# A change to a kernel

A Trainium2 kernel in raw Bass. Each change is traced through the code before it is run; then its result is given, and at the end why.

## The inputs

The reference program's inputs, by name, type and shape:

~~~text
L0_attn_hidden_states: float32 [4, 512, 512]
L0_attn_wq: float32 [512, 512]
L0_attn_bq: float32 [512]
L0_attn_wk: float32 [512, 512]
L0_attn_bk: float32 [512]
L0_attn_wv: float32 [512, 512]
L0_attn_bv: float32 [512]
L0_attn_wl: float32 [512, 512]
L0_attn_bl: float32 [512]
L0_ffn_w1: float32 [1376, 512]
L0_ffn_w2: float32 [1376, 512]
L0_ffn_w3: float32 [512, 1376]
~~~

## The kernel

This version passes the check below. Parts that the changes do not touch are left out, as marked.

~~~python
from contextlib import ExitStack
import numpy as np
import concourse.bass as bass
from concourse import mybir
F32 = mybir.dt.float32
F32R = mybir.dt.float32r
BF16 = mybir.dt.bfloat16
ALU = mybir.AluOpType
ACT = mybir.ActivationFunctionType
AX = mybir.AxisListType
P = 128
NF4 = np.array([-1.0, -0.6961928009986877, -0.5250730514526367, -0.39491748809814453,
                -0.28444138169288635, -0.18477343022823334, -0.09105003625154495, 0.0,
                0.07958029955625534, 0.16093020141124725, 0.24611230194568634,
                0.33791524171829224, 0.44070982933044434, 0.5626170039176941,
                0.7229568362236023, 1.0], dtype=np.float32)
BOUNDS = (NF4[:-1] + NF4[1:]) * np.float32(0.5)
LEVELS = len(BOUNDS)
QBLOCK = 64
EPS = 1e-5
TINY = 1.2e-38
STEEP = float(2.0 ** 64)
def level_bound(i):
    b = BOUNDS[i]
    return float(b if NF4[i + 1] > 0 else np.nextafter(b, np.float32(2.0), dtype=np.float32))
def layer_kernel(nc, x, wq, bq, wk, bk, wv, bv, w1, w2, w3, out):
    B, S, E = x.shape
    T = B * S
    KC = E // P
    H, D = 32, 16
    HID = w1.shape[0]
    NJ = -(-HID // P)
    HLAST = HID - (NJ - 1) * P
    Q4 = 4
    BK, TB = 512, 256
    NBK, NHB = T // BK, T // TB
    TI, GI = TB // Q4, 16
    NG = TI // GI
    GG = NHB * NG
    DV = D + 1
    MV = Q4 * DV
    VS = TI + 4
    J2, TN = 2, TI // 2
    KS = TN + 4
    GROUPS = [range(0, 4), range(4, 8), range(8, 10), range(10, NJ)]
    NJG = 4
    ORDER = [(g, b if g % 2 == 0 else NBK - 1 - b) for g in range(len(GROUPS)) for b in range(NBK)]
    NBL = len(ORDER)
    LAST_G = NBL - NBK
    STEPS = [(n, j) for n in range(NBL) for j in GROUPS[ORDER[n][0]]]
    NS = len(STEPS)
    LAST_STEP = [max(s for s in range(NS) if STEPS[s][0] == n) for n in range(NBL)]
    FIRST_STEP = [min(s for s in range(NS) if STEPS[s][0] == n) for n in range(NBL)]
    FIRST_OF = [FIRST_STEP[NBK * g] for g in range(len(GROUPS))]
    LOADS = [n for n in range(NBL) if n < NBK or ORDER[n][1] not in (ORDER[n - 1][1], ORDER[n - 2][1], ORDER[n - 3][1])]
    DRAIN_AT = {}
    for n in range(1, NBL):
        DRAIN_AT.setdefault(FIRST_STEP[n] + 1, []).append(n - 1)
    DRAIN_AT.setdefault(NS, []).append(NBL - 1)
    def rows_of(j):
        return HLAST if j == NJ - 1 else P
    UNITS = []
    for g, js in enumerate(GROUPS):
        first = len(js) if g == 0 else 1
        UNITS += [("w", g, j) for j in js[:first]] + [("t", g, t) for t in range(2)] + [("w", g, j) for j in js[first:]]
    NU = len(UNITS)
    NU0 = len(GROUPS[0]) + 2
    def pairs(g):
        js, out = list(GROUPS[g]), []
        while js:
            n = 2 if len(js) > 1 and rows_of(js[1]) == P else 1
            out.append(js[:n])
            js = js[n:]
        return out
    def turns_of(u):
        kind, g, _ = UNITS[u]
        return [("f", u, s) for s in range(2 if kind == "w" else len(pairs(g)))]
    def valid(g):
        return min(HID, P * (GROUPS[g][-1] + 1)) - P * GROUPS[g][0]
    def even_width(g):
        return -(-valid(g) // QBLOCK) * QBLOCK
    def odd_width(g):
        return -(-(valid(g) + QBLOCK // 2) // QBLOCK) * QBLOCK
    def width(u):
        kind, g, _ = UNITS[u]
        return 2 * E if kind == "w" else even_width(g) + odd_width(g)
    def parts_of(u):
        kind, _, j = UNITS[u]
        return rows_of(j) if kind == "w" else P
    WMAX = max(width(u) for u in range(NU))
    NBMAX = WMAX // QBLOCK
    NY = 3
    NQK, NV, NCT = 5, 4, 3
    xf = x.rearrange("b s e -> (b s) e")
    of = out.rearrange("b s e -> (b s) e")
    w3_pairs = w3.rearrange("(r two) h -> r (two h)", two=2)
    qk_d = nc.dram_tensor("queries_keys", [2, NBK, E, BK], F32, kind="Internal").ap()
    v_d = nc.dram_tensor("v_blocks", [NHB, E, TB], F32, kind="Internal").ap()
    dq_d = nc.dram_tensor("dequantised", [NU, P, WMAX], F32, kind="Internal").ap()
    x1_d = nc.dram_tensor("x1_parts", [NBK, P, 2, KC, BK], F32, kind="Internal").ap()
    FIRST_LOADS = {3 * KC * (NBK - 1) + at: what for at, what in ((-7, "keys 0"), (-5, "values 0"), (-3, "keys 1"),
                                                                  (1, "queries 0"), (3, "queries 1"))}
    VALUES_FREE = 3 * KC * NBK - KC
    LV_P = [0, 0, 0, 1, 2, 2, 2, 1, 2, 2, 2, 2] + [2, 2, 1, 2, 2, 1, 2, 2, 1, 2, 1, 2] * (NBK - 1)
    LV_P[-3:] = [1, 0, 0]
    LV_A = [2, 1] * (GG // 2)
    for b in range(NBK - 1):
        LV_A[8 * b + 11:8 * b + 14] = [1, 1, 1]
    LV_T = (2, 3)
    LV_F = [(1, 2)] * 2 + [(1, 1)] * 2 + [(1, 0), (1, 2)] + [(2, 3)] * 20 + [(2, 2)] * 13
    LV_F += [(0, 0)] * (NS - len(LV_F))
    TURNS = [("w", 0, c) for c in range(KC)] + [("x", 0, c) for c in range(KC)]
    P_TURNS = {}
    for b in range(NBK):
        if b == 0:
            for c in range(KC):
                P_TURNS.setdefault(c, []).append(("w", 1, c))
                P_TURNS.setdefault(KC + c, []).append(("w", 2, c))
        if b + 1 < NBK:
            for c in range(KC):
                P_TURNS.setdefault(3 * KC * b + 2 * KC - 1 + c, []).append(("x", b + 1, c))
    for tau in range(3 * KC * NBK):
        TURNS += P_TURNS.get(tau, [])
    NPT = len(TURNS)
    HEADS = [range(0, 7), range(7, 14), range(14, 21), range(21, 28), range(28, 32)]
    CT_AT, XT_AT, MOMENTS_AT, NORM_AT = {}, {}, {}, {}
    for b in range(NBK - 1):
        for k in range(len(HEADS)):
            CT_AT.setdefault(8 * b + 11 + k // 2, []).append(("ct", b, k))
        MOMENTS_AT[8 * b + 13] = b
        NORM_AT[8 * b + 14] = b
        for c in range(KC):
            XT_AT.setdefault(8 * b + 15 + c // 2, []).append(("xt", b, c))
    BACK_AT, CONTEXT_AT = {}, {}
    LATE = {8 * b + 8 + k: 8 * b + 14 + k // 2 for b in range(NBK - 1) for k in range(4)}
    for G in range(GG):
        CONTEXT_AT.setdefault(max(G + 4, LATE.get(G, 0)), []).append(G)
        BACK_AT.setdefault(G + 4 if G % 8 == 2 and G > 8 else G + 3, []).append(G)
    for G in range(GG + 1):
        TURNS += CT_AT.get(G, []) + XT_AT.get(G, [])
    T_UNITS = [u for u in range(NU0) if UNITS[u][0] == "t"]
    W_UNITS = [u for u in range(NU0) if UNITS[u][0] == "w"]
    TAIL_1 = [("f", u, s) for u in (W_UNITS[0], T_UNITS[0]) for s in range(2)]
    TAIL_2 = [("f", u, s) for u in (T_UNITS[1], W_UNITS[1]) for s in range(2)]
    TURNS += TAIL_1 + TAIL_2
    CT_LAST = [("ct", NBK - 1, k) for k in range(len(HEADS))]
    XT_LAST = [("xt", NBK - 1, c) for c in range(KC)]
    F_TURNS = {0: [("f", W_UNITS[2], 0), ("f", W_UNITS[2], 1)], 1: [("f", W_UNITS[3], 0), ("f", W_UNITS[3], 1)],
               2: CT_LAST[:2], 3: CT_LAST[2:4], 4: CT_LAST[4:], 6: XT_LAST[:2], 7: XT_LAST[2:]}
    MOMENTS_F, NORM_F = 4, 5
    BEFORE_F = len(LV_P) + len(LV_A) + 1
    done = 0
    finished = []
    for at, n in enumerate(LV_P + LV_A + [sum(p) for p in [LV_T] + LV_F]):
        done += n
        while len(finished) < NU and done >= LEVELS * (len(finished) + 1):
            finished.append(at - BEFORE_F)
    assert len(finished) == NU and finished[NU0 - 1] < -5
    RELOAD_AT = {}
    at = 8
    for u in range(NU0, NU):
        kind, g, _ = UNITS[u]
        back = finished[u] + 1
        if g == 1:
            back = max(back, 9 if kind == "t" else 5)
        else:
            back = max(back, FIRST_OF[g - 1] + 1)
        at = max(at, back + 1)
        if len(F_TURNS.get(at, [])) >= 2:
            at += 1
        F_TURNS.setdefault(at, []).extend(turns_of(u))
        RELOAD_AT.setdefault(back, []).append(u)
        assert at <= FIRST_OF[g] + (1 if kind == "t" else UNITS[u][2] - GROUPS[g][0] - 1), (u, UNITS[u], at)
    for s in range(NS):
        TURNS += F_TURNS.get(s, [])
    TURN = {key: n for n, key in enumerate(TURNS)}
    TAIL_S = (TAIL_1 + TAIL_2)[2:6]
    def bank_of(n):
        if n < NPT:
            return n % 4
        if TURNS[n] in TAIL_S:
            return 2 + TAIL_S.index(TURNS[n]) % 2
        return n % 2
    EARLIER = {key: max((m for m in range(n) if bank_of(m) == bank_of(n)), default=-1) for key, n in TURN.items()}
    HIGH = {key: n for n, key in enumerate(k for k in TURNS if k[0] != "ct")}
    LOW_A = {key: n for n, key in enumerate(k for s in range(8, NS) if s - 1 not in FIRST_OF
                                       for k in F_TURNS.get(s, []) if k[0] == "f")}
    LOW_V = {key: n for n, key in enumerate(k for k in TURNS if k not in LOW_A)}
    with ExitStack() as both, ExitStack() as proj, ExitStack() as att:
        def sb(name, shape, dt, stack=both):
            return stack.enter_context(nc.sbuf_tensor(name, shape, dt))
        def sem(name):
            return both.enter_context(nc.semaphore(name))
        def bank(name, n):
            return both.enter_context(nc.psum_tensor(name, [P, n, 512], F32))
        ident = sb("ident", [P, P], F32)
        bias = sb("bias", [P, 3, KC], F32)
        bound_b = sb("bound_b", [P, LEVELS], F32)
# ... lines 199 to 202 left out
        rstd = sb("rstd", [P, Q4], F32)
        nmr = sb("nmr", [P, Q4], F32)
        crec = sb("crec", [P, 2, 7 * Q4], F32)
        smax = sb("smax", [P, 2, GI], F32)
        nf_max = sb("nf_max", [P, 2, NBMAX], F32)
        nf_den = sb("nf_den", [P, NBMAX], F32)
        nf_rec = sb("nf_rec", [P, NBMAX], F32)
        part = sb("part", [P, T // P, E], F32)
        nf_w = sb("nf_w", [P, 2, WMAX], F32)
        nf_acc = sb("nf_acc", [P, 2, WMAX], F32)
        nf_y = sb("nf_y", [P, NY, WMAX], F32)
        x_hl_0 = sb("x_hl_0", [P, 2, KC, BK], F32R, proj)
        wst = sb("wst", [P, 2, KC, E], F32, proj)
        room = sb("room", [P, 2 * J2 * H * KS - 2 * KC * E + MV * VS], F32, proj)
        w_hl = [sb(f"w_hl{i}", [P, 2, KC, E], F32R, proj) for i in range(3)]
        x_hl_1 = sb("x_hl_1", [P, 2, KC, BK], F32R, proj)
        x_hl = (x_hl_0, x_hl_1)
        qk_p = sb("qk_p", [P, NQK, BK], F32, proj)
        v_t = sb("v_t", [P, NV, BK], F32, proj)
        proj.close()
        q_st = [sb(f"q_st{i}", [P, H, KS], F32, att) for i in range(2)]
        prob = sb("prob", [P, 2, GI, H], F32, att)
        beside = sb("beside", [P, 2 * KC * E - 2 * H * KS - 2 * GI * H], F32, att)
        k_st = [sb(f"k_st{i}", [P, J2, H, KS], F32, att) for i in range(2)]
        v_bd_0 = sb("v_bd_0", [P, MV, VS], F32, att)
        v_bd_1 = sb("v_bd_1", [P, MV, VS], F32, att)
        probT = sb("probT", [P, 2, GI, H], F32, att)
        ctx = sb("ctx", [MV, H, P], F32, att)
        ctmp = sb("ctmp", [P, NCT, 4 * MV], F32, att)
        y_tmp = sb("y_tmp", [P, 7 * Q4 * D], F32, att)
        x1_st = sb("x1_st", [P, 2, 2, BK], F32R, att)
        v_bd = (v_bd_0, v_bd_1)
        att.close()
        x1_hl1 = sb("x1_hl1", [P, 2, KC, BK], F32R)
        f1_ha = sb("f1_ha", [P, 2, KC, NJG * P], F32R)
        spare = sb("spare", [P, 2 * J2 * H * KS - 2 * KC * E], F32)
        x1_hl0 = sb("x1_hl0", [P, 2, KC, BK], F32R)
        hid_hl = sb("hid_hl", [P, 2, 2, BK], F32R)
        silu = sb("silu", [P, 2, BK], F32)
        f1_hb = sb("f1_hb", [P, 2, KC, NJG * P], F32R)
        f1_lb = sb("f1_lb", [P, 2, KC, NJG * P], F32R)
        f3_lb = sb("f3_lb", [P, NJG, E], F32R)
        f3_hb = sb("f3_hb", [P, NJG, E], F32R)
        f3_ha = sb("f3_ha", [P, NJG, E], F32R)
        f1_la = sb("f1_la", [P, 2, KC, NJG * P], F32R)
        f3_la = sb("f3_la", [P, NJG, E], F32R)
        minus_i = sb("minus_i", [P, P], F32R)
        x1_hl = (x1_hl0, x1_hl1)
        f1_a, f3_a, f1_b, f3_b = (f1_ha, f1_la), (f3_ha, f3_la), (f1_hb, f1_lb), (f3_hb, f3_lb)
        f1, f3 = (f1_a, f1_b), (f3_a, f3_b)
        ps_t = bank("ps_t", 2)
        ps_s = bank("ps_s", 2)
        ps_p = bank("ps_p", 4)
        s_ident = sem("s_ident")
        s_const = sem("s_const")
        s_vzero = [sem(f"s_vzero{i}") for i in range(2)]
        s_kzero = sem("s_kzero")
        s_x = [sem(f"s_xin{b}") for b in range(NBK)]
        s_w = [sem(f"s_win{i}") for i in range(3)]
        s_bias = sem("s_bias")
        s_tr = sem("s_tr")
        s_th = sem("s_th")
        s_tl = sem("s_tl")
        s_minus_i = sem("s_minus_i")
        s_rest = sem("s_rest")
        s_ta = sem("s_ta")
        s_proj = sem("s_proj")
        s_qh = sem("s_qh")
        s_vev = sem("s_vev")
        s_stq = [sem(f"s_stq{i}") for i in range(NQK)]
        s_stv = [sem(f"s_stv{i}") for i in range(NV)]
# ... lines 274 to 279 left out
        s_exp = sem("s_exp")
        s_probT = sem("s_probT")
        s_pv = sem("s_pv")
        s_evac = sem("s_evac")
        s_back = sem("s_back")
# ... lines 285 to 321 left out
        def low_done(eng, key):
            if key in LOW_A:
                eng.wait_ge(s_ta, LOW_A[key] + 1)
            else:
                eng.wait_ge(s_tl, LOW_V[key] + 1)
        def wait(eng, s, value):
            if value > 0:
                eng.wait_ge(s, value)
        def of_slot(n, slot, slots):
            return (n - slot + slots - 1) // slots
        def parts_stored(eng, tiles):
            for r in range(NQK):
                wait(eng, s_stq[r], 16 * of_slot(tiles, r, NQK))
        def values_stored(eng, tiles):
            for r in range(NV):
                wait(eng, s_stv[r], 16 * of_slot(tiles, r, NV))
        def x1_stored(eng, b):
            for r in range(2):
                eng.wait_ge(s_stx[r], 16 * 2 * (b + 1))
        def psum_free(eng, tau):
            b, k = divmod(tau, 3 * KC)
            if k < 2 * KC:
                eng.wait_ge(s_qh, 2 * KC * b + k + 1)
            else:
                eng.wait_ge(s_vev, KC * b + k - 2 * KC + 1)
        def down_over(eng, step):
            n = STEPS[step][0]
            if step == LAST_STEP[n]:
                eng.wait_ge(s_sum, Q4 * (n + 1))
            else:
                eng.wait_ge(s_down, step + 1 - n)
        def load_side(eng, i, hb, a):
            (q, j), (b, e) = divmod(a, J2), divmod(hb, 2)
            rows, t0 = slice(32 * q + D * j, 32 * q + D * j + D), TB * e + TI * q + TN * j
            home = q_st[hb % 2][rows, :, 0:TN] if i == 0 else k_st[hb % 2][rows, j, :, 0:TN]
            eng.dma_start(home, qk_d[i, b].rearrange("(d h) t -> d h t", h=H)[:, :, t0:t0 + TN]
                          ).then_inc((s_ldq, s_ldk)[i][hb % 2], 16)
        def load_queries(eng, hb, which=range(Q4 * J2)):
            for a in which:
                load_side(eng, 0, hb, a)
        def load_keys(eng, hb, which=range(Q4 * J2)):
            for a in which:
                load_side(eng, 1, hb, a)
        def load_w(eng, i, q):
            eng.dma_start(wst[32 * q:32 * q + 32, i % 2],
                          (wq, wk, wv)[i].rearrange("(h m q) e -> q h m e", m=KC, q=Q4)[q]).then_inc(s_w[i], 16)
        def load_x(eng, b, e):
            eng.dma_start(part[TI * e:TI * e + TI, cols(b)],
                          xf[BK * b + TB * e:BK * b + TB * e + TB, :].rearrange("(q i) f -> i q f", q=Q4)
                          ).then_inc(s_x[b], 16)
        def blocks(t):
            return t.rearrange("p (b k) -> p b k", k=QBLOCK)
        def turn_bank(key):
            n = bank_of(TURN[key])
            return (ps_t, ps_s)[n // 2][:, n % 2]
        def turn_shape(key):
# ... lines 378 to 384 left out
            js = pairs(g)[s]
            rows, n, at = rows_of(js[0]), len(js), js[0] - GROUPS[g][0]
            src = src.rearrange("h (j r p) -> h j r p", j=2, r=2)[0:rows, 0:n]
            dst = [t[0:rows, at:at + n, TB * k:TB * k + TB].rearrange("h j (p r) -> h j r p", r=2)
                   for t in f3[g % 2]]
            if n == 1:
                src, dst = src[:, 0], [d[:, 0] for d in dst]
            return src, dst
        def cols(b, e=None):
            return slice(Q4 * b, Q4 * b + Q4)
        block = both.enter_context(nc.Block())
        @block.sync
        def _(sp):
            loaded = [0]
            def load_unit():
# ... lines 400 to 405 left out
                if kind == "w":
                    for w in range(2):
                        sp.dma_start(nf_w[0:parts_of(u), u % 2, E * w:E * w + E],
                                     (w1, w2)[w][P * k:P * k + parts_of(u), :]).then_inc(s_nld[u % 2], 16)
                else:
                    rows = w3_pairs[P * k:P * k + P]
                    first, n, odd = P * GROUPS[g][0], even_width(g), odd_width(g)
# ... lines 413 to 415 left out
            def levels(n, state=[0]):
                state[0] += n
                while loaded[0] < NU and state[0] >= LEVELS * (loaded[0] - 1):
                    load_unit()
            def store_unit(u):
                sp.wait_ge(s_dq, u + 1)
                sp.dma_start(dq_d[u, 0:parts_of(u), 0:width(u)], nf_acc[0:parts_of(u), u % 2, 0:width(u)]
                             ).then_inc(s_dst[u % 2], 16)
            stored = [0]
            def store_units(slot):
                while stored[0] < NU and finished[stored[0]] < slot:
                    store_unit(stored[0])
                    stored[0] += 1
            def reload(u):
                kind, g, k = UNITS[u]
                sp.wait_ge(s_dst[u % 2], 16 * (u // 2 + 1))
                if g == 1 and kind == "t":
                    x1_stored(sp, NBK - 1)
                if g >= 2:
                    sp.wait_ge(s_sum, Q4 * NBK * (g - 1))
                if kind == "w":
                    at = P * (k - GROUPS[g][0])
                    for w in range(2):
                        sp.dma_start(f1[g % 2][1][0:parts_of(u), w, :, at:at + P].bitcast(F32),
                                     dq_d[u, 0:parts_of(u), E * w:E * w + E].rearrange("p (c k) -> p c k", c=KC)
                                     ).then_inc(s_rld[u], 16)
                else:
                    for r, first in enumerate((0, even_width(g) + QBLOCK // 2)):
                        home = f3[g % 2][1][:, :, TB * k + P * r:TB * k + P * r + P].bitcast(F32)
                        whole = valid(g) // P
                        if whole:
                            sp.dma_start(home[:, 0:whole], dq_d[u, :, first:first + P * whole].rearrange(
                                "p (j h) -> p j h", h=P)).then_inc(s_rld[u], 16)
                        if valid(g) % P:
                            sp.dma_start(home[:, whole, 0:valid(g) % P],
                                         dq_d[u, :, first + P * whole:first + valid(g)]).then_inc(s_rld[u], 16)
            def load_v(hb):
                for q in range(Q4):
                    sp.dma_start(v_bd[hb % 2][32 * q:32 * q + 32, DV * q:DV * q + D, 0:TI],
                                 v_d[hb].rearrange("(d t) s -> t d s", d=D)[:, :, TI * q:TI * q + TI]
                                 ).then_inc(s_ldv[hb % 2], 16)
            def store_x1(key):
                _, b, c = key
                low_done(sp, key)
                sp.dma_start(x1_d[b, :, :, c], x1_st[:, c % 2].bitcast(F32)).then_inc(s_stx[c % 2], 16)
            def load_x1(n):
                b = ORDER[n][1]
                if n == 0:
                    sp.wait_ge(s_pv, GG - NG)
                elif n == 1:
                    sp.wait_ge(s_probT, GG)
                else:
                    sp.wait_ge(s_up, LAST_STEP[max(k for k in range(n) if ORDER[k][1] == (b + 2) % NBK)] + 1)
                x1_stored(sp, b)
                sp.dma_start(x1_hl[b % 2][:].bitcast(F32), x1_d[b]).then_inc(s_ldx[b % 2], 16)
            for q in range(2):
                load_w(sp, 0, q)
            load_x(sp, 0, 0)
            for q in range(2):
                load_w(sp, 1, q)
            for i, v in enumerate((bq, bk, bv)):
                for q in range(Q4):
                    sp.dma_start(bias[32 * q:32 * q + 32, i, :], v.rearrange("(h m q) -> q h m", m=KC, q=Q4)[q],
                                 allow_slow_non_contiguous=True).then_inc(s_bias, 16)
            load_unit()
            sp.wait_ge(s_tr, TURN[("w", 0, KC - 1)] + 1)
            for q in range(2):
                load_w(sp, 2, q)
            for e in range(2):
                load_x(sp, 1, e)
            load_unit()
            for b in range(2, NBK):
                for e in range(2):
                    load_x(sp, b, e)
            for tau in range(3 * KC * NBK + 1):
                b, k = divmod(tau - 1, 3 * KC)
                if tau and k < 2 * KC:
                    i, m = divmod(k, KC)
                    n = 2 * KC * b + k
# ... lines 495 to 502 left out
                store_units(tau - BEFORE_F)
                if tau < len(LV_P):
                    levels(LV_P[tau])
                first = FIRST_LOADS.get(tau)
# ... lines 507 to 521 left out
            for G in range(GG):
                hb, g = divmod(G, NG)
                store_units(G - len(LV_A) - 1)
                levels(LV_A[G])
                if g == 2 and hb + 1 < NHB:
                    if hb:
                        sp.wait_ge(s_pv, NG * hb)
                    else:
                        sp.wait_ge(s_vzero[1], 2 * Q4)
                    values_stored(sp, KC * ((hb + 1) // 2 + 1))
                    load_v(hb + 1)
                if g == 3 and hb + 2 < NHB:
                    sp.wait_ge(s_score, NG * hb + NG)
                    parts_stored(sp, 2 * KC * ((hb + 2) // 2 + 1))
                    load_queries(sp, hb + 2)
                if g < 2 and 0 < hb < NHB - 1:
                    load_keys(sp, hb + 1, range(4 * g, 4 * g + 4))
                if G == GG - NG:
# ... lines 540 to 547 left out
            def store_out(n, q):
                b = ORDER[n][1]
                sp.wait_ge(s_o, Q4 * (n - LAST_G) + q + 1)
                for e in range(2):
                    t0 = BK * b + TB * e + TI * q
                    sp.dma_start(of[t0:t0 + TI, :], part[TI * e:TI * e + TI, Q4 * b + q]).then_inc(s_out, 16)
            load_x1(1)
            levels(sum(LV_T))
            for s in range(NS):
# ... lines 557 to 559 left out
                if s == 5:
                    sp.wait_ge(s_pv, GG)
                    sp.wait_ge(s_tr, TURN[CT_LAST[-1]] + 1)
                    sp.wait_ge(s_y, len(HEADS) * NBK)
                for u in RELOAD_AT.get(s, []):
                    reload(u)
# ... lines 566 to 568 left out
                for m in LOADS:
                    if m >= 2 and s == LAST_STEP[max(k for k in range(m) if ORDER[k][1] == (ORDER[m][1] + 2) % NBK)]:
                        load_x1(m)
                for m in DRAIN_AT.get(s, []):
# ... lines 573 to 580 left out
        def _(pool):
            pool.memset(ident[:], 0.0).then_inc(s_ident, 1)
            pool.wait_ge(s_ident, 1)
            pool.affine_select(out=ident[:], in_=ident[:], compare_op=ALU.not_equal, fill=1.0, base=0,
                               pattern=[[-1, P]], channel_multiplier=1).then_inc(s_ident, 1)
            for i in range(LEVELS):
# ... lines 587 to 590 left out
            def normalise(u):
                p, w = parts_of(u), width(u)
                pool.wait_ge(s_nrec, u + 1)
                v = blocks(nf_w[0:p, u % 2, 0:w])
                pool.tensor_tensor(v, v, nf_rec[0:p, 0:w // QBLOCK].unsqueeze(2).to_broadcast(
                    [p, w // QBLOCK, QBLOCK]), ALU.mult).then_inc(s_nnorm, 1)
            def scale(u):
                p, w = parts_of(u), width(u)
                pool.wait_ge(s_nacc, LEVELS * (u + 1))
                acc = blocks(nf_acc[0:p, u % 2, 0:w])
                pool.tensor_tensor(acc, acc,
                                   nf_max[0:p, u % 2, 0:w // QBLOCK].unsqueeze(2).to_broadcast(
                                       [p, w // QBLOCK, QBLOCK]), ALU.mult).then_inc(s_dq, 1)
            def around(n):
                for at in range(level[0], min(level[0] + n, LEVELS * NU)):
                    u, i = divmod(at, LEVELS)
                    if i == 8 and u + 1 < NU:
                        normalise(u + 1)
                    if i == LEVELS - 1:
                        scale(u)
                level[0] = min(level[0] + n, LEVELS * NU)
            def clear(slot):
                if slot == 1:
                    pool.wait_ge(s_proj, VALUES_FREE)
                for q in range(Q4):
                    pool.memset(v_bd[slot][:, DV * q:DV * q + DV], 0.0).then_inc(s_vzero[slot], 1)
            def ones(slot):
                pool.wait_ge(s_vzero[slot], Q4)
                for q in range(Q4):
                    pool.memset(v_bd[slot][32 * q:32 * q + 32, DV * q + D], 1.0).then_inc(s_vzero[slot], 1)
                pool.wait_ge(s_vzero[slot], 2 * Q4)
            normalise(0)
            for tau in range(3 * KC * NBK):
# ... lines 624 to 626 left out
                if tau == 3 * KC + 4:
                    pool.wait_ge(s_tr, TURN[("w", 2, KC - 1)] + 1)
                    for i in range(2):
                        pool.memset(k_st[i].rearrange("p j h n -> p (j h n)"), 0.0).then_inc(s_kzero, 1)
# ... lines 631 to 653 left out
        def _(act):
            level = [0]
            def steep(n):
                for at in range(level[0], min(level[0] + n, LEVELS * NU)):
                    u, i = divmod(at, LEVELS)
                    p, w = parts_of(u), width(u)
                    if i == 0:
                        act.wait_ge(s_nnorm, u + 1)
                    wait(act, s_nacc, at - NY + 1)
                    act.activation(nf_y[0:p, at % NY, 0:w], nf_w[0:p, u % 2, 0:w], ACT.Identity,
                                   bias=bound_b[0:p, i:i + 1], scale=STEEP).then_inc(s_ny, 1)
                level[0] = min(level[0] + n, LEVELS * NU)
            def high(key):
                act.wait_ge(s_tr, TURN[key] + 1)
                kind, k, c = key
                if kind == "w":
                    dst, src = w_hl[k][:, 0, c], turn_bank(key)
                elif kind == "x":
                    if k >= 2:
                        act.wait_ge(s_proj, 3 * KC * (k - 1))
                    dst, src = x_hl[k % 2][:, 0, c], turn_bank(key)
                elif kind == "xt":
                    wait(act, s_stx[c % 2], 16 * (2 * k + c // 2))
                    dst, src = x1_st[:, c % 2, 0], turn_bank(key)
                else:
                    src, dst = turn_shape(key)
                    dst = dst[0]
                    g = UNITS[k][1]
                    if g == 0:
                        act.wait_ge(s_score, GG)
                    elif g == 1:
                        x1_stored(act, NBK - 1)
                    else:
                        act.wait_ge(s_sum, Q4 * NBK * (g - 1))
                act.activation(dst, src, ACT.Copy).then_inc(s_th, 1)
            def low(key):
                act.wait_ge(s_rest, LOW_A[key] + 1)
                src, dst = turn_shape(key)
                act.activation(dst[1], src, ACT.Copy).then_inc(s_ta, 1)
            def queries_keys(n):
                b, k = divmod(n, 2 * KC)
                i, m = divmod(k, KC)
                tau = 3 * KC * b + k
                act.wait_ge(s_proj, tau + 1)
                wait(act, s_stq[n % NQK], 16 * (n // NQK))
                act.activation(qk_p[:, n % NQK], ps_p[:, tau % 3], ACT.Identity, bias=bias[:, i, m:m + 1]
                               ).then_inc(s_qh, 1)
            def exp(G):
                act.wait_ge(s_ssub, G + 1)
                act.activation(prob[:, G % 2], prob[:, G % 2], ACT.Exp, scale=1.0 / float(np.sqrt(np.float32(D)))
                               ).then_inc(s_exp, 1)
            def evacuate(G):
                act.wait_ge(s_pv, G + 1)
                wait(act, s_back, G - NCT + 1)
                act.activation(ctmp[:, G % NCT], ps_p[:, G % 2, 0:4 * MV], ACT.Copy).then_inc(s_evac, 1)
            def context(G):
                hb, g = divmod(G, NG)
                b, e = divmod(hb, 2)
                act.wait_ge(s_back, G + 1)
                if e == 0 and g == 0 and b:
                    act.wait_ge(s_tr, TURN[("ct", b - 1, len(HEADS) - 1)] + 1)
                home = ctx[:, :, TI * e:TI * e + TI].rearrange("m h (j n) -> m h j n", j=J2)
                act.activation(home[:, :, :, GI // J2 * g:GI // J2 * g + GI // J2],
                               ps_p[0:MV, 2 + G % 2].rearrange("m (n j h) -> m h j n", j=J2, h=H), ACT.Copy
                               ).then_inc(s_ctx, 1)
            def norm_1(b):
                act.wait_ge(s_nmr, b + 1)
                for q in range(Q4):
                    t = part[:, Q4 * b + q]
                    act.activation(t, t, ACT.Identity, bias=nmr[:, q:q + 1], scale=rstd[:, q:q + 1]
                                   ).then_inc(s_x1, 1)
            def norm_2(n, q):
                act.wait_ge(s_nmr2, Q4 * (n - LAST_G) + q + 1)
                t = part[:, Q4 * ORDER[n][1] + q]
                act.activation(t, t, ACT.Identity, bias=nmr[:, q:q + 1], scale=rstd[:, q:q + 1]).then_inc(s_o, 1)
            for q in range(2, Q4):
                load_w(act, 0, q)
            load_x(act, 0, 1)
            for q in range(2, Q4):
                load_w(act, 1, q)
            for c in range(KC):
                high(("w", 0, c))
            for q in range(2, Q4):
                load_w(act, 2, q)
            for c in range(KC):
                high(("x", 0, c))
            act.wait_ge(s_const, LEVELS + 1)
            act.wait_ge(s_bias, 16 * 3 * Q4)
            for tau in range(3 * KC * NBK):
# ... lines 743 to 749 left out
            for G in range(GG):
                steep(LV_A[G])
                for at in CONTEXT_AT.get(G, []):
                    context(at)
                exp(G)
                if G >= 2:
                    evacuate(G - 2)
                if G == 4:
                    act.wait_ge(s_ident, 2)
                    act.activation(minus_i[:], ident[:], ACT.Copy, scale=-1.0).then_inc(s_minus_i, 1)
                for key in XT_AT.get(G, []):
                    high(key)
# ... lines 762 to 774 left out
            for s in range(NS):
# ... lines 776 to 787 left out
                if s >= 2:
                    down_over(act, s - 2)
                act.activation(hid_hl[0:rows, s % 2, 0], silu[0:rows, s % 2], ACT.Copy).then_inc(s_hh, 1)
                for key in F_TURNS.get(s, []):
                    if key[0] != "ct":
                        high(key)
                if s == NORM_F:
# ... lines 795 to 801 left out
                for q in range(Q4):
                    norm_2(m, q)
        @block.tensor
        def _(pe):
            def three(dst, wh, wl, rh, rl, start, stop):
                pe.matmul(dst, wh, rh, start=start, stop=False)
                pe.matmul(dst, wh, rl, start=False, stop=False)
                return pe.matmul(dst, wl, rh, start=False, stop=stop)
            def turn(key):
                if EARLIER[key] >= 0:
                    low_done(pe, TURNS[EARLIER[key]])
                if key in TAIL_S[:2]:
                    pe.wait_ge(s_ssub, GG)
                kind, k, c = key
                dst = turn_bank(key)
                if kind == "w":
                    pe.wait_ge(s_w[k], 16 * Q4)
                    for m in range(KC):
                        t = pe.transpose(dst[:, m * P:(m + 1) * P], wst[:, k % 2, m, c * P:(c + 1) * P], ident[:])
                elif kind == "x":
                    pe.wait_ge(s_x[k], 32)
                    for q in range(Q4):
                        t = pe.transpose(dst.rearrange("p (e q i) -> p e q i", e=2, q=Q4)[:, :, q],
                                         part[:, Q4 * k + q, c * P:(c + 1) * P], ident[:])
                elif kind == "ct":
                    pe.wait_ge(s_ctx, 2 * NG * (k + 1))
                    for a, h in enumerate(HEADS[c]):
                        t = pe.transpose(dst[:, a * MV:(a + 1) * MV], ctx[:, h], ident[0:MV, 0:MV])
                elif kind == "xt":
                    pe.wait_ge(s_x1, Q4 * (k + 1))
                    for q in range(Q4):
                        t = pe.transpose(dst[:, q * P:(q + 1) * P], part[:, Q4 * k + q, c * P:(c + 1) * P], ident[:])
                else:
                    u, s = k, c
                    kind, g, k = UNITS[u]
                    pe.wait_ge(s_rld[u], 64 if kind == "t" and valid(g) > P and valid(g) % P else 32)
                    if kind == "w":
                        rows, jj = rows_of(k), k - GROUPS[g][0]
                        src = f1[g % 2][1][0:rows, s, :, jj * P:jj * P + P].bitcast(F32)
                        for c in range(KC):
                            t = pe.matmul(dst[:, c * P:c * P + rows], src[:, c], ident[0:rows, 0:rows],
                                          start=c == 0, stop=c == KC - 1, is_transpose=True)
                    else:
                        js = pairs(g)[s]
                        for a, j in enumerate(js):
                            src = f3[g % 2][1][:, j - GROUPS[g][0], TB * k:TB * k + TB].bitcast(F32)
                            for r in range(2):
                                t = pe.matmul(dst[0:rows_of(j), TB * a + P * r:TB * a + P * r + P],
                                              src[:, P * r:P * r + rows_of(j)], ident[:], start=a == r == 0,
                                              stop=a == len(js) - 1 and r == 1, is_transpose=True)
                t.then_inc(s_tr, 1)
            def rest(key):
                pe.wait_ge(s_th, HIGH[key] + 1)
                src, dst = turn_shape(key)
                rows = src.shape[0]
                pe.matmul(src, minus_i[0:rows, 0:rows], dst[0], start=False, stop=True,
                          skip_group_check=True).then_inc(s_rest, 1)
            def project(tau):
# ... lines 860 to 863 left out
                if k == 0:
                    pe.wait_ge(s_th, HIGH[("x", b, KC - 1)] + 1)
                    low_done(pe, ("x", b, KC - 1))
                if b == 0 and m == 0:
                    pe.wait_ge(s_th, HIGH[("w", i, KC - 1)] + 1)
                    low_done(pe, ("w", i, KC - 1))
# ... lines 870 to 874 left out
            def scores(G):
                hb, g = divmod(G, NG)
                if g == 0:
                    pe.wait_ge(s_ldq[hb % 2], 16 * Q4 * J2 * (hb // 2 + 1))
                    pe.wait_ge(s_ldk[hb % 2], 16 * Q4 * J2 * (hb // 2 + 1))
                wait(pe, s_ssub, G - 1)
                for i in range(GI // J2):
                    for q in range(Q4):
                        rows, n = slice(32 * q, 32 * q + 32), GI // J2 * g + i
                        t = pe.matmul(ps_s[32 * q:32 * q + 32, G % 2, J2 * H * i:J2 * H * (i + 1)],
                                      q_st[hb % 2][rows, :, n],
                                      k_st[hb % 2][rows, :, :, n].rearrange("d j h -> d (j h)"), start=True, stop=True)
                t.then_inc(s_score, 1)
            def values(G):
# ... lines 889 to 891 left out
                if g == 0:
                    pe.wait_ge(s_ldv[hb % 2], 16 * Q4 * (hb // 2 + 1))
                pe.wait_ge(s_probT, G + 1)
                wait(pe, s_evac, G - 1)
                for i in range(GI):
                    a, j = divmod(i, 4)
                    token = TN * (i % J2) + GI // J2 * g + i // J2
                    t = pe.matmul(ps_p[32 * j:32 * j + 32, G % 2, a * MV:(a + 1) * MV], probT[:, G % 2, i],
                                  v_bd[hb % 2][:, :, token], start=True, stop=True)
                t.then_inc(s_pv, 1)
            def back(G):
                pe.wait_ge(s_evac, G + 1)
                wait(pe, s_ctx, G - 1)
                for a in range(4):
                    t = pe.transpose(ps_p[0:MV, 2 + G % 2, P * a:P * a + P], ctmp[:, G % NCT, a * MV:(a + 1) * MV],
                                     ident[:])
                t.then_inc(s_back, 1)
            def gate_up(s):
# ... lines 910 to 928 left out
            def down(s):
# ... lines 930 to 933 left out
                pe.wait_ge(s_hl, s + 1)
                if n % NBK == 0 and s == FIRST_STEP[n]:
                    last = turns_of(UNITS.index(("t", g, 1)))[-1]
                    pe.wait_ge(s_th, HIGH[last] + 1)
# ... lines 938 to 941 left out
                for q in range(Q4):
                    if s == FIRST_STEP[n]:
                        wait(pe, s_drain, Q4 * (n - 1) + q + 1)
                    hh, hl = (hid_hl[0:rows, s % 2, a, q * P:(q + 1) * P] for a in range(2))
                    t = three(ps_p[:, q], hh, hl, fh, fl, s == FIRST_STEP[n], s == LAST_STEP[n])
                    if s == LAST_STEP[n]:
# ... lines 948 to 961 left out
            for G in range(GG):
# ... lines 963 to 965 left out
                for key in CT_AT.get(G, []):
                    turn(key)
                for at in BACK_AT.get(G, []):
                    back(at)
                for key in XT_AT.get(G, []):
# ... lines 971 to 993 left out
        def _(dve):
            level = [0]
            def biggest(u):
                p, w = parts_of(u), width(u)
                dve.wait_ge(s_nld[u % 2], 32 * (u // 2 + 1))
                wait(dve, s_dq, u - 1)
                dve.tensor_reduce(nf_max[0:p, u % 2, 0:w // QBLOCK], blocks(nf_w[0:p, u % 2, 0:w]), AX.X, ALU.max,
                                  apply_absolute_value=True).then_inc(s_nmax, 1)
            def denominator(u):
                p, nb = parts_of(u), width(u) // QBLOCK
                dve.wait_ge(s_nmax, u + 1)
                dve.tensor_scalar(nf_den[0:p, 0:nb], nf_max[0:p, u % 2, 0:nb], TINY, None, ALU.max
                                  ).then_inc(s_nden, 1)
            def reciprocal(u):
                p, nb = parts_of(u), width(u) // QBLOCK
                dve.wait_ge(s_nden, u + 1)
                dve.reciprocal(nf_rec[0:p, 0:nb], nf_den[0:p, 0:nb]).then_inc(s_nrec, 1)
            BEFORE = {6: biggest, 7: denominator, 8: reciprocal}
            def lift(n):
                for at in range(level[0], min(level[0] + n, LEVELS * NU)):
# ... lines 1014 to 1017 left out
                    if i == 0:
                        wait(dve, s_dst[u % 2], 16 * (u // 2))
                        dve.tensor_scalar(acc, y, float(NF4[1]), float(NF4[0]), ALU.min, ALU.max
                                          ).then_inc(s_nacc, 1)
                    else:
                        dve.wait_ge(s_nacc, at)
                        dve.scalar_tensor_tensor(out=acc, in0=y, scalar=float(NF4[i + 1]), in1=acc,
                                                 op0=ALU.min, op1=ALU.max).then_inc(s_nacc, 1)
                    if i in BEFORE and u + 1 < NU:
                        BEFORE[i](u + 1)
                level[0] = min(level[0] + n, LEVELS * NU)
            def low(key):
# ... lines 1030 to 1036 left out
                elif kind == "xt":
                    hi, lo = x1_st[:, c % 2, 0], x1_st[:, c % 2, 1]
                else:
                    src, (hi, lo) = turn_shape(key)
                dve.tensor_tensor(lo, src, hi.bitcast(F32), ALU.subtract).then_inc(s_tl, 1)
            def value(n):
                b, m = divmod(n, KC)
                tau = 3 * KC * b + 2 * KC + m
                dve.wait_ge(s_proj, tau + 1)
                wait(dve, s_stv[n % NV], 16 * (n // NV))
                dve.tensor_scalar(v_t[:, n % NV], ps_p[:, tau % 3], bias[:, 2, m:m + 1], None, ALU.add
                                  ).then_inc(s_vev, 1)
            def scores_of(G):
                return ps_s[:, G % 2].rearrange("p (i t) -> p i t", t=H)
            def highest(G):
                dve.wait_ge(s_score, G + 1)
                dve.tensor_reduce(smax[:, G % 2], scores_of(G), AX.X, ALU.max).then_inc(s_smax, 1)
            def shift(G):
                dve.wait_ge(s_smax, G + 1)
                dve.tensor_tensor(prob[:, G % 2], scores_of(G), smax[:, G % 2].unsqueeze(2).to_broadcast([P, GI, H]),
                                  ALU.subtract).then_inc(s_ssub, 1)
            def swap(G):
                dve.wait_ge(s_exp, G + 1)
                wait(dve, s_pv, G - 1)
                dve.transpose(probT[:, G % 2].rearrange("p i h -> p (i h)"),
                              prob[:, G % 2].rearrange("p i h -> p (i h)")).then_inc(s_probT, 1)
            def add_context(key):
                _, b, k = key
                hs = HEADS[k]
                n, h = len(HEADS) * b + k, len(hs)
                dve.wait_ge(s_tr, TURN[key] + 1)
                src = turn_bank(key)[:, 0:h * MV].rearrange("p (h q d) -> p h q d", q=Q4, d=DV)
                rec = crec[:, k % 2, 0:h * Q4].rearrange("p (h q) -> p h q", q=Q4)
                dve.reciprocal(rec, src[:, :, :, D]).then_inc(s_crec, 1)
# ... lines 1071 to 1077 left out
            def moments(b):
                dve.wait_ge(s_y, len(HEADS) * (b + 1))
                for q in range(Q4):
                    dve.bn_stats(st6[:, q], part[:, Q4 * b + q]).then_inc(s_bn, 1)
                for q in range(Q4):
                    dve.wait_ge(s_bn, Q4 * b + q + 1)
                    dve.bn_aggr(mv[:, q], st6[:, q]).then_inc(s_mv, 1)
                dve.wait_ge(s_mv, Q4 * (b + 1))
                dve.tensor_scalar(ve[:], mv[:, :, 1], EPS, None, ALU.add).then_inc(s_ve, 1)
            def mean_shift(b):
                dve.wait_ge(s_rstd, b + 1)
                dve.scalar_tensor_tensor(out=nmr[:], in0=mv[:, :, 0], scalar=-1.0, in1=rstd[:],
                                         op0=ALU.mult, op1=ALU.mult).then_inc(s_nmr, 1)
# ... lines 1091 to 1144 left out
            def shift_2(a, q):
                dve.wait_ge(s_rstd2, a)
                dve.scalar_tensor_tensor(out=nmr[:, q:q + 1], in0=mv[:, q, 0:1], scalar=-1.0, in1=rstd[:, q:q + 1],
                                         op0=ALU.mult, op1=ALU.mult).then_inc(s_nmr2, 1)
# ... lines 1149 to 1173 left out
_INS = ["L0_attn_hidden_states", "L0_attn_wq", "L0_attn_bq", "L0_attn_wk", "L0_attn_bk", "L0_attn_wv",
        "L0_attn_bv", "L0_ffn_w1", "L0_ffn_w2", "L0_ffn_w3"]
def kernel(**inputs):
# ... lines 1177 to 1180 left out
    for name in _INS:
        a = np.ascontiguousarray(inputs[name])
        arrays[f"in_{name}"] = a
        args.append(nc.dram_tensor(f"in_{name}", a.shape, mybir.dt.from_np(a.dtype), kind="ExternalInput").ap())
    shape = inputs["L0_attn_hidden_states"].shape
    args.append(nc.dram_tensor("out_0", shape, F32, kind="ExternalOutput").ap())
# ... lines 1187 to 1190 left out
~~~

## The check

Each version is built for the chip and then run in the instruction-level simulator with its race detector on. The run must end, and the outputs must be finite and agree with the reference within bounds. A version can fail by a data race, a semaphore race, a deadlock, NaN or inf, wrong values, a read of memory that it has not written, or a refusal by the build. The simulator fills memory that was never written with NaN and refuses most reads of bytes that still belong to an earlier tile.

## Change 1, to the kernel above

~~~diff
--- before.py
+++ after.py
@@ -131,11 +131,8 @@
         NORM_AT[8 * b + 14] = b
         for c in range(KC):
             XT_AT.setdefault(8 * b + 15 + c // 2, []).append(("xt", b, c))
-    BACK_AT, CONTEXT_AT = {}, {}
-    LATE = {8 * b + 8 + k: 8 * b + 14 + k // 2 for b in range(NBK - 1) for k in range(4)}
-    for G in range(GG):
-        CONTEXT_AT.setdefault(max(G + 4, LATE.get(G, 0)), []).append(G)
-        BACK_AT.setdefault(G + 4 if G % 8 == 2 and G > 8 else G + 3, []).append(G)
+    BACK_AT = {G + 3: [G] for G in range(GG)}
+    CONTEXT_AT = {G + 4: [G] for G in range(GG)}
     for G in range(GG + 1):
         TURNS += CT_AT.get(G, []) + XT_AT.get(G, [])
     T_UNITS = [u for u in range(NU0) if UNITS[u][0] == "t"]
@@ -227,23 +224,26 @@
         v_bd_0 = sb("v_bd_0", [P, MV, VS], F32, att)
         v_bd_1 = sb("v_bd_1", [P, MV, VS], F32, att)
         probT = sb("probT", [P, 2, GI, H], F32, att)
-        ctx = sb("ctx", [MV, H, P], F32, att)
+        ctx_0 = sb("ctx_0", [MV, H, P], F32, att)
         ctmp = sb("ctmp", [P, NCT, 4 * MV], F32, att)
         y_tmp = sb("y_tmp", [P, 7 * Q4 * D], F32, att)
         x1_st = sb("x1_st", [P, 2, 2, BK], F32R, att)
+        ctx_1 = sb("ctx_1", [MV, H, P], F32, att)
+        ctx = (ctx_0, ctx_1)
         v_bd = (v_bd_0, v_bd_1)
         att.close()
-        x1_hl1 = sb("x1_hl1", [P, 2, KC, BK], F32R)
+        f3_ha = sb("f3_ha", [P, NJG, E], F32R)
+        hid_hl = sb("hid_hl", [P, 2, 2, BK], F32R)
         f1_ha = sb("f1_ha", [P, 2, KC, NJG * P], F32R)
         spare = sb("spare", [P, 2 * J2 * H * KS - 2 * KC * E], F32)
         x1_hl0 = sb("x1_hl0", [P, 2, KC, BK], F32R)
-        hid_hl = sb("hid_hl", [P, 2, 2, BK], F32R)
+        x1_hl1 = sb("x1_hl1", [P, 2, KC, BK], F32R)
         silu = sb("silu", [P, 2, BK], F32)
+        f1_lb = sb("f1_lb", [P, 2, KC, NJG * P], F32R)
+        f3_hb = sb("f3_hb", [P, NJG, E], F32R)
         f1_hb = sb("f1_hb", [P, 2, KC, NJG * P], F32R)
-        f1_lb = sb("f1_lb", [P, 2, KC, NJG * P], F32R)
         f3_lb = sb("f3_lb", [P, NJG, E], F32R)
-        f3_hb = sb("f3_hb", [P, NJG, E], F32R)
-        f3_ha = sb("f3_ha", [P, NJG, E], F32R)
+        behind = sb("behind", [P, 1088 // 4], F32)
         f1_la = sb("f1_la", [P, 2, KC, NJG * P], F32R)
         f3_la = sb("f3_la", [P, NJG, E], F32R)
         minus_i = sb("minus_i", [P, P], F32R)
@@ -463,7 +463,7 @@
                 if n == 0:
                     sp.wait_ge(s_pv, GG - NG)
                 elif n == 1:
-                    sp.wait_ge(s_probT, GG)
+                    sp.wait_ge(s_pv, GG)
                 else:
                     sp.wait_ge(s_up, LAST_STEP[max(k for k in range(n) if ORDER[k][1] == (b + 2) % NBK)] + 1)
                 x1_stored(sp, b)
@@ -710,9 +710,9 @@
                 hb, g = divmod(G, NG)
                 b, e = divmod(hb, 2)
                 act.wait_ge(s_back, G + 1)
-                if e == 0 and g == 0 and b:
-                    act.wait_ge(s_tr, TURN[("ct", b - 1, len(HEADS) - 1)] + 1)
-                home = ctx[:, :, TI * e:TI * e + TI].rearrange("m h (j n) -> m h j n", j=J2)
+                if e == 0 and g == 0 and b >= 2:
+                    act.wait_ge(s_tr, TURN[("ct", b - 2, len(HEADS) - 1)] + 1)
+                home = ctx[b % 2][:, :, TI * e:TI * e + TI].rearrange("m h (j n) -> m h j n", j=J2)
                 act.activation(home[:, :, :, GI // J2 * g:GI // J2 * g + GI // J2],
                                ps_p[0:MV, 2 + G % 2].rearrange("m (n j h) -> m h j n", j=J2, h=H), ACT.Copy
                                ).then_inc(s_ctx, 1)
@@ -826,7 +826,7 @@
                 elif kind == "ct":
                     pe.wait_ge(s_ctx, 2 * NG * (k + 1))
                     for a, h in enumerate(HEADS[c]):
-                        t = pe.transpose(dst[:, a * MV:(a + 1) * MV], ctx[:, h], ident[0:MV, 0:MV])
+                        t = pe.transpose(dst[:, a * MV:(a + 1) * MV], ctx[k % 2][:, h], ident[0:MV, 0:MV])
                 elif kind == "xt":
                     pe.wait_ge(s_x1, Q4 * (k + 1))
                     for q in range(Q4):
~~~

### Trace

1. The hunks in order.
 - Tables: `LATE` goes; `BACK_AT` becomes G+3 and `CONTEXT_AT` G+4 for every G.
 - SBUF, `att` stack: `ctx` becomes `ctx_0` in the same place, and `ctx_1` is added after `x1_st`.
 - SBUF, feed-forward names: `f3_ha`, `hid_hl`, `x1_hl1`, `f1_lb`, `f3_hb`, `f1_hb` change places; `behind` (1088 bytes) is new.
 - `load_x1(1)` waits on `s_pv` >= GG instead of `s_probT` >= GG.
 - `context`: the guard becomes b >= 2 on ("ct", b-2), and the home is `ctx[b % 2]`.
 - The "ct" turn reads `ctx[k % 2]`.

2. Constants. H*D = 512, so E = 512 and KC = 4. BK = 512, TB = 256, TI = 64, NG = 4, KS = 36, DV = 17, MV = 68, VS = 68. `x1_hl` has two slots and ORDER indexes (b+2) % NBK, which fits NBK = 4; then NHB = 8 and GG = 32. `8 * b + 11` fits two half blocks of NG = 4 per block.

3. Sizes per partition in bytes, from O, the offset after the `both` tensors.
 - `att`: q_st 2 x 32*36*4 = 9216; prob 2*16*32*4 = 4096; beside (4096-2304-1024)*4 = 3072; together 16384. k_st 2 x 9216 = 18432. v_bd_0 and v_bd_1 68*68*4 = 18496 each. probT 4096. ctx_0 32*128*4 = 16384. ctmp 3*272*4 = 3264. y_tmp 7*4*16*4 = 1792. x1_st 2*2*512*4 = 8192. ctx_1 16384.
 - Offsets: q_st0 0, q_st1 4608, prob 9216, beside 13312, k_st 16384, v_bd_0 34816, v_bd_1 53312, probT 71808, ctx_0 75904, ctmp 92288, y_tmp 95552, x1_st 97344, ctx_1 105536 to 121920.
 For q_st, each is 32*36*4 = 4608 and two make 9216, as the offsets use.

4. Projection stack: x_hl_0 0 to 16384; wst 16384 to 32768; room (4608-4096+4624)*4 = 20544 to 53312; w_hl three of 16384: 53312, 69696, 86080 to 102464; x_hl_1 102464 to 118848; qk_p 5*2048 = 10240 to 129088; v_t 8192 to 137280.

5. Feed-forward: f3_ha 4*512*4 = 8192 at 0 to 8192; hid_hl 8192 to 16384; f1_ha 16384 to 32768; spare (4608-4096)*4 = 2048 to 34816; x1_hl0 34816 to 51200; x1_hl1 51200 to 67584; silu 4096 to 71680; f1_lb 71680 to 88064; f3_hb 88064 to 96256; f1_hb 96256 to 112640; f3_lb 112640 to 120832; behind 1088 to 121920; f1_la 121920 to 138304; f3_la to 146496; minus_i to 147008. Before, with x1_hl1 16384, f1_ha, spare and x1_hl0 to 51200, then hid_hl 59392, silu 63488, f1_hb 79872, f1_lb 96256, f3_lb 104448, f3_hb 112640, f3_ha 120832, f1_la 137216, f3_la 145408, minus_i 145920. The end grows by exactly 1088. Whether SBUF has that room cannot be formed, since lines of allocations are left out. The `both` tensors visible: part 16 x 2048 = 32768; WMAX = max(1024, 512+576 = 1088), so nf_w and nf_acc 8704 each, nf_y 13056; ident 512; together about 64 KiB. With 147008 that is about 211000, near 208 KiB.

6. That sum needs bytes. Visible `both`: ident 512, bias 48, bound_b 60, rstd 16, nmr 16, crec 2*28*4 = 224, smax 128, nf_max 2*17*4 = 136, nf_den 68, nf_rec 68, part 32768, nf_w 8704, nf_acc 8704, nf_y 13056: total 64508. Four lines are left out, holding st6 (4*6*4 = 96), mv (32), ve (16) and perhaps a little more. Adding 147008 gives 211516, plus about 200 is near 211.7 thousand, and padding of small tensors to 32 bytes adds at most some 200. Against about 208 KiB there is about 1 KiB left. The fit is close but the known names stay inside.

7. Does the new `ctx_1` meet the projection's memory? It lies 105536 to 121920, over x_hl_1 (to 118848) and qk_p slots 0 and 1 (118848 to 122944). It is first written by `context(8)` (b = 1), at G = 12. x_hl_1's readers are projections of block 3, all finished before attention begins if the projection loop ends before G = 0 on PE; context waits `s_back` >= 9, behind the PE queue. qk_p slots are read by stores to `qk_d`; `load_queries(hb+2)` passes `parts_stored(2*KC*((hb+2)//2+1))`. At hb = 4, g = 3 (G = 19) all 32 tiles are certified. For G = 12 only those of hb = 2 or 3, 16 tiles, are. The last occupants of slots 0 and 1 are tiles 30 and 31 (30 % 5 = 0, 31 % 5 = 1). Does ACT's context(8) have a wait for their store?

8. In the passing code `y_tmp`, x1_st and ctmp lie on w_hl2 and below 105536, so nothing of attention touched qk_p; f1_la (120832) did, later. Ordering for context(8) must come through waits seen. ACT itself waits `s_stq[n % NQK]` >= 16*(n//NQK) before writing tile n: for tile 31, 16*6, which certifies store 26, not 31. Chains: exp(G) waits `s_ssub`, from scores(G), which waits `s_ldq` for hb, from load_queries behind `parts_stored`. By G = 12, scores(12) is issued for hb = 3: load_queries(3) at G = 7 uses parts_stored(2*4*2 = 16). Yet the SP queue issues in order: whether SP waits on the store of tiles 30, 31 earlier depends on omitted lines. ACT at G = 12 runs context(8) before exp(12).

9. Does a page of SP order give more? The SP projection loop issues stores and waits `s_qh`; DMA completion follows only from a semaphore. Values: `values_stored(KC*...)` covers v tiles, not qk. Load_keys(hb+1) at g < 2 has no parts_stored, resting on load_queries. The omitted lines 507 to 521 and 540 to 547 might wait. Race detection counts ordering by semaphores, so an early `parts_stored` over all 32 tiles would be needed: `load_queries(hb+2)` asks it only when (hb+2)//2+1 = 4, that is first at hb = 4, G = 19. The layout places `ctx_1` deliberately at the end with size chosen for `behind`, but the store of tiles 30 and 31 is not a visible predecessor. A DMA on several engines is not ordered with a later one except by its semaphore, as the Trainium skill's DMA page says.10. The changed layout elsewhere.
 - `f3_ha` (0 to 8192) covers only `q_st`: `high` for g = 0 waits `s_score` >= 32. `prob` starts at 9216, so it is missed.
 - `hid_hl` covers `q_st1`, `prob` and `beside`: ACT reaches it after evacuating group 31, whose `s_pv` follows `swap(31)`.
 - `x1_hl1` covers v_bd_0's end and v_bd_1: the new `s_pv` >= GG closes it.
 - `f1_lb` covers probT and ctx_0: step s == 5 waits `s_pv` and the last "ct" turn. `f1_hb` and `f3_hb` follow `x1_stored(act, NBK - 1)`.
 - `f3_lb` covers ctx_1 and is reloaded after slot 9. `f1_la` starts at 121920, ctx_1's exact end.

11. Schedule of backs and contexts. At G = 11, ACT runs `context(7)` after `back(7)` (PE, G = 10), and the "ct" turns at G = 11 wait `s_ctx` >= 8 without needing `back(8)`, queued behind them. `context(10)` moves from 15 to 14 with `back(10)` at 13; `evacuate(10)` is at ACT 12. `context(16)` at G = 20 waits for ct 0, issued at PE 11 to 13. No cycle appears. Writing ctx[1] while ct of block 0 reads ctx[0] is disjoint.

12. Back to step 8, followed to its end. The first-load slots (tau 29 to 39) precede tile 31's evacuation (tau 43), so their waits cannot certify it. The waits on `s_stq` that reach ACT by G = 12 come through `load_queries` up to hb = 3 (16 tiles). The hb = 4 load at G = 11 asks 24. Tiles 30 and 31 are not among them, and `context(8)` waits only `s_back`. Left-out SP lines after the projection could hold one more wait; the printed ones do not.

13. Weighing. The space sum fits narrowly, the wait swap is sound, and the schedule closes. What stays open is `context(8)` and its successors writing ctx_1 at 118848 to 121920, on partitions 0 to 67, over qk_p slots 0 and 1, whose stores of tiles 30 and 31 are not waited for until G = 19. The forecast is a data race between an ACT write and a DMA read, with a pass possible only through an unseen wait.

Verdict before the run: it fails with a data race (chance of passing: 36 in 100).

### Result

The version passed the check. It also gave the right result on a Trainium2 chip.

## Why change 1 passed

A near version failed with a data race:

~~~text
RaceCondition: Single-core race (core 0)
WRITE(x1_st) without proper synchronization with prior op WRITE(f1_lb) that updates s_rld6 to 16, but this WRITE only waited on s_rld6 >= 0. The prior op is SDMA packets on HWDGE queue of SP (qSPDynamicHW) engines 0,1,2,3,4,5,6,7,8,9,10,11,12,13,14,15 (#290 on engine 0).
Prior Instruction I-522 :  SP DMACopy wait:S[s_dst0]>=64 out=[dt.float32@f1_lb_set:[[4096, 128], [512, 4], [1, 128]]] in=[dt.float32@dequantised_set+835584:[[1088, 128], [128, 4], [1, 128]]] queue=qSPDynamicHW mode=Copy oob_is_err=True cce_op=AluOpType.bypass single_packet=False ant_dge_precooked=True  update:S[s_rld6]+=16
[cut]
~~~

From that version to this one:

~~~diff
--- before.py
+++ after.py
@@ -240,7 +240,7 @@
         x1_hl1 = sb("x1_hl1", [P, 2, KC, BK], F32R)
         silu = sb("silu", [P, 2, BK], F32)
+        f1_lb = sb("f1_lb", [P, 2, KC, NJG * P], F32R)
+        f3_hb = sb("f3_hb", [P, NJG, E], F32R)
         f1_hb = sb("f1_hb", [P, 2, KC, NJG * P], F32R)
-        f3_hb = sb("f3_hb", [P, NJG, E], F32R)
-        f1_lb = sb("f1_lb", [P, 2, KC, NJG * P], F32R)
         f3_lb = sb("f3_lb", [P, NJG, E], F32R)
         behind = sb("behind", [P, 1088 // 4], F32)
~~~

The place nearest to breaking is the reload of group 1's weights into `f1_lb`. Unit 6 is `("w", 1, 4)`, and `back = max(back, 9 if kind == "t" else 5)` lets it start at step 5. In `reload`, a "w" unit of group 1 waits on `s_dst`; `x1_stored` guards only the "t" units. XT_LAST writes `x1_st` at steps 6 and 7.

In this version `f1_lb` lies at 71680 to 88064, over the last 128 bytes of `v_bd_1`, `probT` and most of `ctx_0`. The step 5 waits, `sp.wait_ge(s_pv, GG)` and the one on `CT_LAST[-1]`, cover their last readers. `x1_st` (97344 to 105536) now lies under `f1_hb`, 96256 to 112640, which `high` writes for group 1 only after `x1_stored(act, NBK - 1)`.

The near version put `f1_hb` at 71680 and `f1_lb` at 96256, over `x1_st`. Its message names just that: `WRITE(x1_st)` against the DMA into `f1_lb` that raises `s_rld6`, with `wait:S[s_dst0]>=64`, and no wait on `s_rld6`.

The rule, from the code and the message: a buffer filled at step 5 must not overlap one still written at steps 6 and 7.

The trace in hindsight. Step 9 went wrong, and steps 12 and 13 rest on it: "A DMA on several engines is not ordered with a later one except by its semaphore". The Trainium skill's DMA page says more: within one queue of one engine, once a later descriptor completes, an earlier one has finished reading, though not writing. The stores of tiles 30 and 31 only read `qk_p`, and reading is all `context(8)` must follow.

The printed chain: `context(8)` waits `s_back` >= 9, and back through `s_evac`, `s_pv`, `s_probT`, `s_exp`, `s_ssub`, `s_smax` and `s_score` comes `scores(8)`, which waits `s_ldq[0]` >= 256. `load_queries(sp, 2)` at G = 3 follows the projection loop's stores, whose own lines are left out, on SP's queue, and its 16-partition shape uses 16 engines. That this is also what satisfied the detector is likely; the run does not say.

Step 7's "16 tiles" for G = 12 holds for what reaches ACT: the load at G = 11 asks 24, as step 12 has it, but the first to wait on that load is `scores(16)`. Step 10 closed `f1_lb` correctly.

To carry over. When a buffer is moved over memory that an earlier DMA only reads, check whether a later, waited DMA on the same queue and engines already proves that read finished. When reload targets swap places, compare each one's first fill with the last write of the buffer beneath it.
